# A change to a kernel

A Trainium2 kernel in raw Bass. Each change is traced through the code before it is run; then its result is given, and at the end why.

## The inputs

From the reference program:

~~~python
kernel_name = 'mk_gps_d1_gnn_r16_1ee476'
~~~

The reference program's inputs, by name, type and shape:

~~~text
x: float32 [625, 512]
src: int32 [10000]
dst: int32 [10000]
edge_type_2: int32 [10000]
L0_gnn_basis1: float32 [30, 512, 512]
L0_gnn_att1: float32 [2, 30]
L0_gnn_gate_w1: float32 [2, 512, 1]
L0_gnn_root1: float32 [512, 512]
L0_gnn_bias1: float32 [512]
L0_gnn_basis2: float32 [30, 512, 512]
L0_gnn_att2: float32 [2, 30]
L0_gnn_gate_w2: float32 [2, 512, 1]
L0_gnn_root2: float32 [512, 512]
L0_gnn_bias2: float32 [512]
L0_mix_w: float32 [256, 512]
L0_mix_Wkqv: float32 [512, 1536]
L0_mix_bkqv: float32 [1536]
L0_mix_Wo: float32 [512, 512]
L0_mix_bo: float32 [512]
L0_mix_W1: float32 [512, 512]
L0_mix_b1: float32 [512]
L0_mix_W2: float32 [512, 512]
L0_mix_b2: float32 [512]
L0_mix_g1: float32 [512]
L0_mix_be1: float32 [512]
L0_mix_g2: float32 [512]
L0_mix_be2: float32 [512]
L0_ffn_Wr_sp: float32 [512, 8]
L0_ffn_br_sp: float32 [8]
L0_ffn_Wr_fq: float32 [512, 8]
L0_ffn_br_fq: float32 [8]
L0_ffn_Ws1: float32 [512, 128]
L0_ffn_bs1: float32 [128]
L0_ffn_Ws2: float32 [128, 512]
L0_ffn_bs2: float32 [512]
L0_ffn_W1_sp: float32 [8, 512, 128]
L0_ffn_b1_sp: float32 [8, 128]
L0_ffn_W2_sp: float32 [8, 128, 512]
L0_ffn_b2_sp: float32 [8, 512]
L0_ffn_W1_fq: float32 [8, 512, 128]
L0_ffn_b1_fq: float32 [8, 128]
L0_ffn_W2_fq: float32 [8, 128, 512]
L0_ffn_b2_fq: float32 [8, 512]
~~~

## The kernel

This version passes the check below. Parts that the changes do not touch are left out, as marked.

~~~python
from contextlib import ExitStack
import concourse.bass as bass
from concourse import mybir
F32, F32R, F16 = mybir.dt.float32, mybir.dt.float32r, mybir.dt.float16
I32, I16 = mybir.dt.int32, mybir.dt.int16
ALU, ACT, AX = mybir.AluOpType, mybir.ActivationFunctionType, mybir.AxisListType
RMAX = bass.bass_isa.ReduceOp.max
NODES, D = 625, 512
NT, TP = 5, 125
NPAD, HALF = 628, 314
KT = D // 128
EDGES, ET, TE = 10000, 80, 125
TB, GROUPS = 4, 80 // 4
CW = 626
CB = CW // 2
REL_KEY = 1000
EXACT = 4096
REL, BASES = 2, 30
GB = 8
NG = (BASES + GB - 1) // GB
QI = 16
CHUNKS = D // QI // 4
PARTS = 2 * CHUNKS * NG
WIDE = 6 * NG
M = 256
E, FF = 8, 128
BANK = 512
def gnn_mix_ffn(nc, x, src, dst, edge_type, basis1, att1, gate_w1, root1, bias1, basis2, att2, gate_w2,
# ... lines 29 to 31 left out
    with ExitStack() as ctx:
        def sem(name):
            return ctx.enter_context(nc.semaphore(name))
        top = [16512]
        def region(size):
            at = top[0]
            top[0] += -(-size // 32) * 32
            assert top[0] <= 229344, top[0]
            return at
        def place(name, shape, dtype, at):
            return nc.alloc_sbuf_tensor_at(name, shape, dtype, offset=-(-at // 32) * 32)
        def own(name, shape, dtype=F32):
            n = {F32: 4, F32R: 4, I32: 4, F16: 2, I16: 2}[dtype]
            for s in shape[1:]:
                n *= s
            return place(name, shape, dtype, region(n))
        ident = own("ident", [128, 128])
        colv = own("colv", [128, 45])
        bias_row = own("bias_row", [128, 6, D])
        gate_hi = own("gate_hi", [128, 2, KT, REL], F32R)
        gate_lo = own("gate_lo", [128, 2, KT, REL], F32R)
# ... lines 53 to 71 left out
        KB628, KB512 = KT * NPAD * 4, NT * D * 4
        counts = own("counts", [TP, NT, REL * CW], I16)
        r_ring = region(4 * 8192)
        r_split = region(4 * 8192)
        stag = own("stag", [128, 2, D])
        r_wraw = region(KT * REL * D * 4)
        r_raw = region(2 * KT * D * 4)
        r_ht = region(2 * KB628)
        r_h1t = region(KB512)
        r_u = region(2 * KB512)
        r_cf = region(NT * CW * 4)
        r_extra = region(18720)
        ring = [place(f"ring{i}", [128, 4 * D], F32, r_ring + i * 8192) for i in range(8)]
        xa = place("xa", [TP, NT, D], F32, r_u)
        xn = place("xn", [TP, NT, D], F32, r_h1t)
        xn2 = place("xn2", [TP, NT, D], F32, r_extra)
        gate_rows = place("gate_rows", [REL, 2, D], F32, r_wraw)
        att_rep = place("att_rep", [REL, 2, BASES * QI], F32, r_wraw + 8448)
        att_rows = place("att_rows", [REL, 2, BASES], F32, r_wraw + 8192)
        row_vec = place("row_vec", [45, 128], F32, r_wraw + 4096)
        oh_n = place("oh_n", [TE, 2 * TB, CW], F16, r_cf)
        oh_m = place("oh_m", [TE, 2 * TB, REL * TE], F16, r_raw + 8192)
        zeros = place("zeros", [TE, TE], F16, r_cf + 2 * TB * CW * 2)
        xt_tmp = [place(f"xt_tmp{i}", [128, KT, TP], F32, r_raw + 12288 + i * 2016) for i in range(2)]
        o = r_u + KB512
        iota_n = place("iota_n", [TE, CW], F16, o)
        iota_m = place("iota_m", [TE, REL * TE], F16, o + 1280)
        keys = place("keys", [TE, 2, ET], F32, o + 2528)
        key_m = place("key_m", [TE, NT, ET], F32, o + 3200)
        edge_i = place("edge_i", [ET, 3, TE], I32, o + 4800)
        edge_f = place("edge_f", [ET, 3, TE], F32, o + 6304)
        key_r = place("key_r", [ET, TE], F32, o + 7808)
        o += 8320
        mnmx = place("mnmx", [ET, 2], F32, o)
        tile_id = place("tile_id", [ET, 2, NT], F32, o + 32)
        tile_ii = place("tile_ii", [ET, 2, NT], I32, o + 96)
        node_lo = place("node_lo", [ET, NT], F32, o + 160)
        in_lo = place("in_lo", [ET, NT], F32, o + 192)
        in_hi = place("in_hi", [ET, NT], F32, o + 224)
        bound = place("bound", [ET, 2, NT], F32, o + 256)
        bound_all = place("bound_all", [ET, 2, NT], F32, o + 320)
        range_f = place("range_f", [1, 3, NT], F32, o + 384)
        mean_acc = place("mean_acc", [TP, 2, NT], F32, o + 448)
        square_acc = place("square_acc", [TP, 2, NT], F32, o + 512)
        minus_mean = place("minus_mean", [TP, 2, NT], F32, o + 576)
        shift = place("shift", [TP, 2, NT], F32, o + 640)
        rstd_x = place("rstd_x", [TP, 2, NT], F32, o + 704)
        w_raw = place("w_raw", [128, KT, REL, D], F32, r_wraw)
        piece_raw = [place(f"piece_raw{i}", [128, KT, D], F32, r_raw + i * KT * D * 4) for i in range(2)]
        piece_hi = [place(f"piece_hi{i}", [128, KT, D], F32R, a) for i, a in
                    enumerate((r_split, r_split + 16384, r_wraw))]
# ... lines 123 to 130 left out
        u_lo = [place(f"u_lo{l}", [TP, NT, D], F32R, a) for l, a in enumerate((r_extra, r_ring + KB512))]
        cf = place("cf", [TP, NT, CW], F32R, r_cf)
        row_tmp = place("row_tmp", [TP, 2, D], F32, r_extra + 14336)
        gate_row = place("gate_row", [REL, NPAD], F32, r_extra + 10240)
# ... lines 135 to 137 left out
        v = place("v", [TP, NT, D], F32, r_u + KB512)
        kp = place("kp", [TP, NT, M], F32, r_cf)
        qpt = place("qpt", [128, 2, NPAD], F32, r_cf + 5120)
        wt_hi = place("wt_hi", [128, KT, M], F32R, r_extra + 10240)
        wt_lo = place("wt_lo", [128, KT, M], F32R, r_extra + 10240 + 4096)
# ... lines 143 to 183 left out
        XR = 3
# ... lines 185 to 194 left out
        ps = ctx.enter_context(nc.psum_tensor("ps", [128, 8, BANK], F32))
        rel_dram = [nc.dram_tensor(f"rel_dram{l}", (KT, REL, CHUNKS, QI, D), F32, kind="Internal").ap()
                    for l in range(2)]
        route_dram = nc.dram_tensor("route_dram", (2 * E, NPAD), F32, kind="Internal").ap()
        edges_in, x_in, rows_in, smalls_in = sem("edges_in"), sem("x_in"), sem("rows_in"), sem("smalls_in")
# ... lines 200 to 233 left out
        feat_mm, feat_exp, feat_ready, qp_t, qpt_ready = (
            sem("feat_mm"), sem("feat_exp"), sem("feat_ready"), sem("qp_t"), sem("qpt_ready"))
        v_mm, v_ready, kv_mm, kv_hi_done, kv_ready, ksum_ready, kvw_mm, kvw_hi_done, kvw_ready, qp_hi_done, qp_ready, d_mm, rec_ready = (
            sem("v_mm"), sem("v_ready"), sem("kv_mm"), sem("kv_hi_done"), sem("kv_ready"), sem("ksum_ready"), sem("kvw_mm"), sem("kvw_hi_done"),
            sem("kvw_ready"), sem("qp_hi_done"), sem("qp_ready"), sem("d_mm"), sem("rec_ready"))
# ... lines 239 to 250 left out
        NX = 2 * E + 1
        HIDDEN = [(0, 0), (1, 0), (0, 1), (1, 1)] + [(e, h) for e in range(2, NX) for h in range(2)]
        HID_AT = {eh: n for n, eh in enumerate(HIDDEN)}
        HB = 6
        ex_split, ex_used, hid_mm, hid_ready, hg_ready, ffn_mm, final_ready = (
            sem("ex_split"), sem("ex_used"), sem("hid_mm"), sem("hid_ready"), sem("hg_ready"), sem("ffn_mm"), sem("final_ready"))
        dve_own, pool_own = sem("dve_own"), sem("pool_own")
        basis_rows = [b.rearrange("b (c q t) o -> c b q (t o)", q=QI, t=KT) for b in (basis1, basis2)]
        LOADED = {"k": 0, "q": 1, "v": 2, "Wo": 3, "W1": 4, "W2": 5, "root1": 6, "root2": 7}
        ORDER = ["k", "q", "v", "Wo", "W1", "W2", "rel1_0", "root1", "rel1_1", "rel2_0", "root2", "rel2_1"]
        PIECE = {name: n for n, name in enumerate(ORDER)}
        SPLIT_OF_LOAD = [PIECE[name] for name in LOADED]
        def piece(name):
            s = PIECE[name]
            return s, piece_hi[s % 2 if s else 2], piece_lo[s % 2 if s else 2]
# ... lines 266 to 274 left out
        BACK = [(0, 2), (2, 4), (4, 8), (8, 16)]
        C_G1, C_BE1, C_G2, C_BE2, C_BK, C_B1, C_EXP = 0, 4, 8, 12, 16, 24, 28
        AGG = [0, 1, 2, 5, 6]
        UB = [7, 4, 3]
        LB = [7, 4]
        def u_bank(i):
            return LB[i % 2] if i < 2 * NT else (3, 4, 7)[(i - 2 * NT) % 3]
        COUNT_BANK = [[0, 1], [2, 7]]
        def basis_turn(i):
            if i < WIDE:
                return i % 8, i // 8 + 1
            return i % 4, (WIDE - 1 - i % 4) // 8 + 1 + (i - WIDE) // 4 + 1
        def rel_bank(ch):
            return 3 + ch % 2 if ch < 2 * CHUNKS - 2 else 3
        block = ctx.enter_context(nc.Block())
        @block.sync
        def _(sp):
            def load_part(i):
                ch, g = divmod(i, NG)
                nb = min(GB, BASES - g * GB)
                slot, _ = basis_turn(i)
                if i >= WIDE:
                    sp.wait_ge(basis_used, i - 4 + 1)
                elif i >= 8:
                    sp.wait_ge(basis_used, i - 8 + 1)
                sp.dma_start(ring[slot][0:nb * QI, :], basis_rows[ch // CHUNKS][ch % CHUNKS, g * GB:g * GB + nb]
                             ).then_inc(basis_in[slot], 16)
            def store_chunk(ch):
                sp.wait_ge(rel_evac, ch + 1)
                sp.dma_start(rel_dram[ch // CHUNKS][:, :, ch % CHUNKS].rearrange("t r q n -> (t r) q n"),
                             stag[:, ch % 2, :]).then_inc(rel_out[ch % 2], 16)
            def read_relations(l):
                for s in rel_out:
                    sp.wait_ge(s, 16 * (CHUNKS // 2) * (l + 1))
                if l == 0:
                    sp.wait_ge(piece_used, PIECE["k"] + 1)
                else:
                    sp.wait_ge(split_done, PIECE["rel1_1"] + 1)
                for t in range(KT):
                    sp.dma_start(w_raw[:, t, :, :], rel_dram[l][t].rearrange("r c q n -> (c q) r n")
                                 ).then_inc(rel_back[t], 16)
            def load_piece(name):
                n = LOADED[name]
                if n >= 2:
                    sp.wait_ge(split_done, SPLIT_OF_LOAD[n - 2] + 1)
                for s in piece_src[name]:
                    sp.dma_start(piece_raw[n % 2][:, :, :], s).then_inc(raw_in[n % 2], 16)
            for k, a in enumerate((src, dst, edge_type)):
                sp.dma_start(edge_i[:, k, :], a.rearrange("(t e) -> t e", e=TE)).then_inc(edges_in, 16)
            for l, a in enumerate((att1, att2)):
                sp.dma_start(att_rows[:, l, :], a).then_inc(att_in, 16)
# ... lines 326 to 342 left out
            for n, a in enumerate((bias1, bias2, bkqv[2 * D:3 * D], bo, b2, bs2)):
                sp.dma_start(bias_row[:, n, :], a.partition_broadcast(128)).then_inc(smalls_in, 16)
            between = {24: [(load_piece, "q")], 27: [(load_piece, "v")], 30: [(load_piece, "Wo")],
                       34: [(load_piece, "W1")], 40: [(load_piece, "W2")], 39: [(read_relations, 0)],
# ... lines 347 to 368 left out
            def load_expert(e):
                if e == 0:
                    sp.wait_ge(split_done, PIECE["root2"] + 1)
                if e >= XR:
                    sp.wait_ge(ex_split, e - XR + 1)
                sp.dma_start(ex_raw[:, e % XR, 0, :].rearrange("p (t f) -> p t f", t=KT),
                             ex_w1[e].rearrange("(p t) f -> p t f", p=128)).then_inc(ex_in[e % XR], 16)
                sp.dma_start(ex_raw[:, e % XR, 1, :], ex_w2[e]).then_inc(ex_in[e % XR], 16)
# ... lines 377 to 396 left out
        def _(pool):
            n = [0]
            def own_step(ins):
                ins.then_inc(pool_own, 1)
                n[0] += 1
                pool.wait_ge(pool_own, n[0])
# ... lines 403 to 422 left out
            pool.partition_all_reduce(bound_all[:].rearrange("p a j -> p (a j)"),
                                      bound[:].rearrange("p a j -> p (a j)"), ET, RMAX).then_inc(bound_max, 1)
            for a in (xt_hi, xt_lo):
                pool.memset(a[:, :, NODES:NPAD].bitcast(F32), 0.0).then_inc(consts_ready, 1)
            for k in range(2):
                pool.wait_ge(mean_sum, k + 1)
                pool.tensor_scalar(minus_mean[:, k, :], mean_acc[:, k, :], -1.0 / D, None, ALU.mult).then_inc(minus_mean_ready, 1)
                pool.wait_ge(square_sum, k + 1)
                own_step(pool.tensor_scalar(rstd_x[:, k, :], square_acc[:, k, :], 1.0 / D, 1e-5, ALU.mult, ALU.add))
                own_step(pool.tensor_tensor(rstd_x[:, k, :], rstd_x[:, k, :], neg_half_pow[:], ALU.pow))
                pool.tensor_tensor(shift[:, k, :], minus_mean[:, k, :], rstd_x[:, k, :], ALU.mult).then_inc(rstd_ready, 1)
            def power(k, t):
                pool.wait_ge(var_ready, k)
                pool.tensor_tensor(rstd[:, t:t + 1], veps[:, t:t + 1], neg_half_pow[:, t:t + 1], ALU.pow).then_inc(rstd_ready, 1)
# ... lines 437 to 475 left out
            for t in range(NT):
                pool.wait_ge(yn_ready, t + 1)
                pool.tensor_tensor(y[:, t, :], y[:, t, :], bias_row[0:TP, 4, :], ALU.add).then_inc(y_plus_b, 1)
            split("W2")
            split("rel1_0")
# ... lines 481 to 483 left out
            for t in range(NT):
                pool.wait_ge(xm_ready, t + 1)
                pool.tensor_tensor(y[:, t, :], y[:, t, :], x_again[:, t, :], ALU.add).then_inc(xm_plus_x, 1)
            split("rel2_0")
            split("root2")
# ... lines 489 to 496 left out
            def split_expert(e):
                pool.wait_ge(ex_hi_done, e + 1)
                raw, hi, lo = ex_raw[:, e % XR], ex_hi[:, e % 4], ex_lo[:, e % 4]
                pool.tensor_tensor(lo, raw, hi.bitcast(F32), ALU.subtract).then_inc(ex_split, 1)
            split_expert(0)
            split_expert(1)
            for t in range(NT):
                power(NT + t + 1, t)
                pool.wait_ge(rstd_ready, 2 + NT + t + 1)
                pool.tensor_scalar(x1_shift[:, t:t + 1], stat[:, t, 0:1], rstd[:, t:t + 1], -1.0, ALU.mult, ALU.mult
                                   ).then_inc(x1_shift_ready, 1)
            split_expert(2)
# ... lines 509 to 515 left out
            for e in range(4, NX):
                split_expert(e)
                t = e - 5
                if 0 <= t < NT:
                    pool.wait_ge(x1n_ready, t + 1)
                    pool.tensor_tensor(x1[:, t, :], x1[:, t, :], bias_row[0:TP, 5, :], ALU.add).then_inc(x1_plus_b, 1)
        @block.vector
        def _(dve):
            n = [0]
            def own_step(ins):
                ins.then_inc(dve_own, 1)
                n[0] += 1
                dve.wait_ge(dve_own, n[0])
            def stats(source, t):
                own_step(dve.bn_stats(bn[:, t, :], source))
                own_step(dve.bn_aggr(stat[:, t, :], bn[:, t, :]))
            def add_eps(t):
                dve.tensor_scalar(veps[:, t:t + 1], stat[:, t, 1:2], 1e-5, None, ALU.add).then_inc(var_ready, 1)
            def normalise(target, source, t):
                return dve.tensor_scalar(target, source, stat[:, t, 0:1], rstd[:, t:t + 1], ALU.subtract, ALU.mult)
            dve.wait_ge(iotas_ready, 4)
            own_step(dve.tensor_scalar(tile_id[:], tile_id[:], 1.0 / TB, -(TB - 1.0) / (2 * TB), ALU.mult, ALU.add))
            own_step(dve.tensor_copy(tile_ii[:], tile_id[:]))
            own_step(dve.tensor_copy(tile_id[:], tile_ii[:]))
            own_step(dve.tensor_scalar(tile_id[:, 0, :], tile_id[:, 0, :], -1.0, float(GROUPS), ALU.mult, ALU.add))
            own_step(dve.tensor_scalar(tile_id[:, 1, :], tile_id[:, 1, :], 1.0, None, ALU.add))
            dve.wait_ge(edges_in, 48)
            own_step(dve.tensor_copy(edge_f[:], edge_i[:]))
            own_step(dve.tensor_scalar(key_r[:], edge_f[:, 2, :], 0.0, float(REL_KEY), ALU.not_equal, ALU.mult))
            dve.tensor_tensor(key_r[:], key_r[:], edge_f[:, 1, :], ALU.add).then_inc(key_ready, 1)
            dve.tensor_reduce(mnmx[:, 0:1], edge_f[:, 1, :], AX.X, ALU.min).then_inc(dve_own, 1)
            n[0] += 1
            own_step(dve.tensor_reduce(mnmx[:, 1:2], edge_f[:, 1, :], AX.X, ALU.max))
            own_step(dve.tensor_scalar(mnmx[:, 0:1], mnmx[:, 0:1], -(TP - 1.0), None, ALU.add))
            own_step(dve.tensor_scalar(in_hi[:], node_lo[:], mnmx[:, 1:2], None, ALU.is_le))
            own_step(dve.tensor_scalar(in_lo[:], node_lo[:], mnmx[:, 0:1], None, ALU.is_ge))
            own_step(dve.tensor_tensor(in_lo[:], in_lo[:], in_hi[:], ALU.mult))
            own_step(dve.tensor_tensor(bound[:, 0, :], tile_id[:, 0, :], in_lo[:], ALU.mult))
            dve.tensor_tensor(bound[:, 1, :], tile_id[:, 1, :], in_lo[:], ALU.mult).then_inc(bound_ready, 1)
            dve.wait_ge(keys_t, 1)
            own_step(dve.tensor_copy(keys[:].rearrange("p a t -> p (a t)"), ps[0:TE, 6, 0:2 * ET]))
            for j in range(NT):
                dve.tensor_scalar(key_m[:, j, :], keys[:, 1, :], float(-TP * j), None, ALU.add).then_inc(dve_own, 1)
                n[0] += 1
            dve.wait_ge(dve_own, n[0])
            dve.wait_ge(ident_ready, 1)
            dve.tensor_reduce(sel_q[:], ident[:].rearrange("p (b q) -> p q b", b=GB), AX.X, ALU.add).then_inc(dve_own, 1)
            n[0] += 1
            sel_q_made = n[0]
            dve.wait_ge(bound_max, 1)
            own_step(dve.tensor_scalar(range_f[:, 1, :], bound_all[0:1, 1, :], 1.0, None, ALU.max))
            own_step(dve.tensor_scalar(range_f[:, 0, :], bound_all[0:1, 0, :], -1.0, float(GROUPS), ALU.mult, ALU.add))
            own_step(dve.tensor_scalar(bound_all[0:1, 0, :], range_f[:, 1, :], -1.0, None, ALU.add))
            own_step(dve.tensor_tensor(range_f[:, 0, :], range_f[:, 0, :], bound_all[0:1, 0, :], ALU.min))
            own_step(dve.tensor_tensor(range_f[:, 2, :], range_f[:, 1, :], range_f[:, 0, :], ALU.subtract))
            dve.tensor_copy(range_i[:], range_f[:]).then_inc(range_ready, 1)
            dve.wait_ge(range_ready, 1)
            turn = dve.alloc_register("turn")
            dve.reg_mov(turn, 0)
            for j in range(NT):
                lo = dve.value_load(range_i[0:1, 0, j:j + 1], min_val=0, max_val=GROUPS - 1)
                hi = dve.value_load(range_i[0:1, 1, j:j + 1], min_val=1, max_val=GROUPS)
                with dve.Fori(lo, hi) as group:
                    dve.reg_add(turn, turn, 1)
                    k = dve.snap(turn)
                    dve.wait_ge(group_used, k)
                    s = k % 2
                    for h in range(TB):
                        dve.tensor_scalar(oh_n[:, bass.ds(TB * s + h, 1), :], iota_n[:], keys[:, 0, bass.ds(TB * group + h, 1)],
                                          None, ALU.is_equal)
                        last = dve.tensor_scalar(oh_m[:, bass.ds(TB * s + h, 1), :], iota_m[:],
                                                 key_m[:, j, bass.ds(TB * group + h, 1)], None, ALU.is_equal)
                    last.then_inc(one_hot, 1)
                if j == 0:
                    dve.wait_ge(dve_own, sel_q_made)
                    dve.wait_ge(att_col_ready, 2)
                    a = sel_att[:].rearrange("p l g r q -> p (l g r) q")
                    dve.tensor_tensor(a, att_col[:].rearrange("p l g r -> p (l g r)").unsqueeze(2).to_broadcast([128, 2 * NG * REL, QI]),
                                      sel_q[:].unsqueeze(1).to_broadcast([128, 2 * NG * REL, QI]), ALU.mult).then_inc(sel_ready, 1)
                    dve.wait_ge(gate_w_hi, 1)
                    gate_ps = ps[:, 5, 64:64 + 2 * KT * REL]
                    dve.tensor_tensor(gate_lo[:].rearrange("p l t r -> p (l t r)"), gate_ps,
                                      gate_hi[:].rearrange("p l t r -> p (l t r)").bitcast(F32), ALU.subtract).then_inc(gate_w_ready, 1)
                if j == 2:
                    for c in range(2):
                        dve.wait_ge(wt_hi_done, c + 1)
                        dve.tensor_tensor(wt_lo[:, 2 * c:2 * c + 2, :], ps[:, 5 + c, :].rearrange("p (t m) -> p t m", t=2),
                                          wt_hi[:, 2 * c:2 * c + 2, :].bitcast(F32), ALU.subtract).then_inc(wt_ready, 1)
            def halves(b):
                return ps[:, b:b + 2, 0:HALF]
            def in_halves(ap):
                return ap.rearrange("p (h m) -> p h m", h=2)
            def project(z):
                for c in range(KT):
                    i = KT * z + c
                    dve.wait_ge(kq_hi_done, i + 1)
                    dve.scalar_tensor_tensor(out=in_halves(kq_lo[:, c, :]), in0=halves((0, 5)[c % 2]),
                                             scalar=colv[:, C_BK + i:C_BK + i + 1],
                                             in1=in_halves(kq_hi[:, c, :]).bitcast(F32),
                                             op0=ALU.add, op1=ALU.subtract).then_inc(kq_ready, 1)
                dve.wait_ge(xd_mm, z + 1)
                dve.tensor_copy(xd[:], ps[0:TP, 2, 0:NT]).then_inc(xd_ready, 1)
                for t in range(NT):
                    i = NT * z + t
                    dve.wait_ge(feat_exp, i + 1)
                    if z == 0:
                        dve.tensor_scalar(kp[:, t, :], feat[:, i % 2, :], 1.0 / 16, None, ALU.mult).then_inc(feat_ready, 1)
                    else:
                        dve.tensor_scalar(feat[:, i % 2, :], feat[:, i % 2, :], 1.0 / 16, None, ALU.mult).then_inc(feat_ready, 1)
                        if t == 0:
                            own_step(dve.memset(qpt[:, :, NODES:NPAD], 0.0))
                        dve.wait_ge(qp_t, t + 1)
                        dve.tensor_copy(qpt[:, :, t * TP:(t + 1) * TP],
                                        ps[:, (0, 1)[t % 2], 0:2 * TP].rearrange("p (c m) -> p c m", c=2)).then_inc(qpt_ready, 1)
            project(0)
            dve.wait_ge(count_bound, 1)
            own_step(dve.tensor_reduce(count_max[0:1, 0:1], count_max[0:1, :], AX.X, ALU.max))
            own_step(dve.tensor_scalar(count_max[0:1, 1:2], count_max[0:1, 0:1], float(EXACT), None, ALU.is_gt))
            dve.tensor_copy(many_i[:], count_max[0:1, 1:2]).then_inc(many_ready, 1)
            project(1)
            for t in range(NT):
                dve.wait_ge(v_mm, t + 1)
                dve.wait_ge(smalls_in, 16 * 6)
                dve.tensor_tensor(v[:, t, :], ps[0:TP, (6, 5)[t % 2], :], bias_row[0:TP, 2, :], ALU.add).then_inc(v_ready, 1)
            dve.wait_ge(qp_hi_done, 1)
            dve.tensor_tensor(qp_lo, qpt[:], qp_hi.bitcast(F32), ALU.subtract).then_inc(qp_ready, 1)
            dve.wait_ge(kv_mm, 1)
            dve.tensor_copy(ksum[:], ps[:, 2, 8:10]).then_inc(ksum_ready, 1)
            dve.wait_ge(kv_hi_done, 1)
            dve.tensor_tensor(kvt_lo[:].rearrange("p (b c) m -> p b (c m)", b=2), ps[:, 0:2, :],
                              kvt_hi[:].rearrange("p (b c) m -> p b (c m)", b=2).bitcast(F32), ALU.subtract).then_inc(kv_ready, 1)
            dve.wait_ge(d_mm, 1)
            own_step(dve.tensor_scalar(rec[:], ps[0:TP, 2, 16:16 + NT], 1e-8, None, ALU.add))
            dve.reciprocal(rec[:], rec[:]).then_inc(rec_ready, 1)
            dve.wait_ge(kvw_hi_done, 1)
            dve.tensor_tensor(kvw_lo[:], ps[:, 5:7, :], kvw_hi[:].bitcast(F32), ALU.subtract).then_inc(kvw_ready, 1)
            dve.wait_ge(rec_ready, 1)
            def normalise_y(t):
                dve.wait_ge(rstd_ready, 2 + t + 1)
                if t >= 2:
                    dve.wait_ge(h2_t, t - 1)
                normalise(yn[:, t % 2, :], y[:, t, :], t).then_inc(yn_ready, 1)
            for t in range(NT):
                dve.wait_ge(wo_mm, t + 1)
                own_step(dve.scalar_tensor_tensor(out=y[:, t, :], in0=ps[0:TP, AGG[t], :], scalar=rec[:, t:t + 1],
                                                  in1=bias_row[0:TP, 3, :], op0=ALU.mult, op1=ALU.add))
                own_step(dve.tensor_tensor(y[:, t, :], y[:, t, :], v[:, t, :], ALU.add))
                stats(y[:, t, :], t)
                add_eps(t)
                if t in (1, 2):
                    normalise_y(t - 1)
            normalise_y(2)
            normalise_y(3)
            for t in range(NT):
                dve.wait_ge(h2_hi_done, t + 1)
                dve.tensor_tensor(h2t_lo[:, :, t * TP:(t + 1) * TP], h2_tmp[t % 2][:], h2t_hi[:, :, t * TP:(t + 1) * TP].bitcast(F32),
                                  ALU.subtract).then_inc(h2t_ready, 1)
                if t == 1:
                    normalise_y(4)
            for c in range(KT):
                dve.wait_ge(act_done, c + 1)
                own_step(dve.tensor_copy(act_hi[:, c, :], act_tmp[:, c % 2, :]))
                dve.tensor_tensor(act_lo[:, c, :], act_tmp[:, c % 2, :], act_hi[:, c, :].bitcast(F32), ALU.subtract).then_inc(act_ready, 1)
            def rest_of_transposed(i, t):
                dve.wait_ge(hT_hi, i + 1)
                dve.tensor_tensor(ht_lo[:, :, t * TP:(t + 1) * TP], ps[:, LB[t % 2], 0:KT * TP].rearrange("p (t m) -> p t m", t=KT),
                                  ht_hi[:, :, t * TP:(t + 1) * TP].bitcast(F32), ALU.subtract).then_inc(hT_ready, 1)
            for t in range(NT):
                dve.wait_ge(w2_mm, t + 1)
                dve.wait_ge(y_plus_b, t + 1)
                dve.tensor_tensor(y[:, t, :], ps[0:TP, AGG[t], :], y[:, t, :], ALU.add).then_inc(xm_ready, 1)
                rest_of_transposed(t, t)
            many = dve.value_load(many_i[0:1, 0:1], min_val=0, max_val=1)
            def messages(l):
                dve.wait_ge(gates_ready, l + 1)
                for r in range(REL):
                    a = 2 * l + r
                    for t in range(NT):
                        i = a * NT + t
                        dve.wait_ge(u_hi_done, i + 1)
                        dve.scalar_tensor_tensor(out=u_lo[l][:, t, :], in0=ps[0:TP, u_bank(i), :], scalar=gates[:, t, r:r + 1],
                                                 in1=u_hi[l][:, t, :].bitcast(F32), op0=ALU.mult, op1=ALU.subtract).then_inc(u_ready, 1)
                    with dve.If(many):
                        dve.wait_ge(cf_ready, (a + 1) * NT)
                        last = dve.tensor_tensor(cf[:], counts[:, :, r * CW:(r + 1) * CW], cf[:].bitcast(F32), ALU.subtract)
                        last.then_inc(rest_ready, 1)
                        dve.wait_ge(rest_used, a + 1)
                        dve.tensor_copy(cf[:], counts[:, :, r * CW:(r + 1) * CW]).then_inc(rest_ready, 1)
            messages(0)
            for t in range(NT):
                dve.wait_ge(agg_done, t + 1)
                if t >= 2:
                    dve.wait_ge(hT_t, NT + t - 1)
                dve.tensor_tensor(row_tmp[:, t % 2, :], ps[0:TP, AGG[t], :], bias_row[0:TP, 0, :], ALU.add).then_inc(h_added, 1)
                if t >= 2:
                    rest_of_transposed(NT + t - 2, t - 2)
# ... lines 712 to 714 left out
            def x1_of(t):
                dve.wait_ge(agg_done, NT + t + 1)
                dve.wait_ge(xm_plus_x, t + 1)
                if t == 0:
                    dve.wait_ge(split_done, PIECE["rel2_1"] + 1)
                own_step(dve.tensor_tensor(x1[:, t, :], ps[0:TP, AGG[t], :], y[:, t, :], ALU.add))
                stats(x1[:, t, :], t)
                add_eps(t)
            def x1_rest(t):
                dve.wait_ge(x1_hi_done, t + 1)
                dve.tensor_tensor(x1t_lo[:, :, t * TP:(t + 1) * TP], ps[:, AGG[t], 0:KT * TP].rearrange("p (t m) -> p t m", t=KT),
                                  x1t_hi[:, :, t * TP:(t + 1) * TP].bitcast(F32), ALU.subtract).then_inc(x1t_ready, 1)
# ... lines 727 to 754 left out
            def over(ap):
                return ap.rearrange("p t b -> p (t b)").unsqueeze(2).to_broadcast([TP, 2 * NT, E])
            def flat(a):
                return a[:].rearrange("p t b e -> p (t b) e")
# ... lines 759 to 766 left out
            own_step(dve.reciprocal(gate_p[:], denom[:]))
            dve.tensor_tensor(flat(route), flat(route), over(gate_p[:]), ALU.mult).then_inc(route_ready, 1)
            own_step(dve.memset(route_t[:, NODES:NPAD], 0.0))
            dve.wait_ge(route_tr, 1)
# ... lines 771 to 776 left out
            for t in range(NT):
                dve.wait_ge(ffn_mm, t + 1)
                dve.wait_ge(x1_plus_b, t + 1)
                if t >= 2:
                    dve.wait_ge(stored[t % 2], 16 * (t // 2))
                dve.tensor_tensor(final[:, t % 2, :], ps[0:TP, AGG[t], :], x1[:, t, :], ALU.add).then_inc(final_ready, 1)
        @block.scalar
        def _(act):
            def halves(b):
                return ps[:, b:b + 2, 0:HALF]
            def in_halves(ap):
                return ap.rearrange("p (h m) -> p h m", h=2)
            def evac_relation(ch):
                act.wait_ge(rel_sum, ch + 1)
                if ch >= 2:
                    act.wait_ge(rel_out[ch % 2], 16 * (ch // 2))
                act.activation(stag[:, ch % 2, :], ps[:, rel_bank(ch), :], ACT.Copy).then_inc(rel_evac, 1)
# ... lines 794 to 821 left out
            def read_counts(j):
                act.wait_ge(count_mm, j + 1)
                for r in range(REL):
                    for h in range(2):
                        i = (j * REL + r) * 2 + h
                        last = act.activation(counts[:, j, r * CW + h * CB:r * CW + (h + 1) * CB], ps[0:TP, COUNT_BANK[r][h], 0:CB],
                                              ACT.Copy, accum_out=count_acc[:, i:i + 1])
                last.then_inc(count_ready, 1)
            def scaled(target, bank, column_g, column_b):
                for c in range(KT):
                    last = act.activation(target[:, c, :], ps[:, bank, c * TP:(c + 1) * TP], ACT.Identity,
                                          bias=colv[:, column_b + c:column_b + c + 1], scale=colv[:, column_g + c:column_g + c + 1])
                return last
            def scale_xt(t):
                act.wait_ge(xt_t, t + 1)
                if t >= 2:
                    act.wait_ge(xt_ready, t - 1)
                if t == 0:
                    act.wait_ge(cols_ready, 1)
                scaled(xt_tmp[t % 2], 5 + t % 2, C_G1, C_BE1).then_inc(xt_scaled, 1)
                act.wait_ge(xt_scaled, t + 1)
                act.activation(xt_hi[:, :, t * TP:(t + 1) * TP], xt_tmp[t % 2][:], ACT.Copy).then_inc(xt_hi_done, 1)
# ... lines 844 to 867 left out
            def project(z):
                for c in range(KT):
# ... lines 870 to 875 left out
                    if z and c == 0:
                        act.wait_ge(feat_mm, NT)
                    act.activation(in_halves(kq_hi[:, c, :]), halves((0, 5)[c % 2]), ACT.Identity, bias=bias).then_inc(kq_hi_done, 1)
                evac_relation(6 + z)
                act.wait_ge(xd_ready, z + 1)
                for t in range(NT):
                    i = NT * z + t
                    act.wait_ge(feat_mm, i + 1)
                    if i >= 2:
                        if i >= NT + 2:
# ... lines 886 to 919 left out
            def split_transposed(i, t):
                act.wait_ge(hT_t, i + 1)
                act.activation(ht_hi[:, :, t * TP:(t + 1) * TP], ps[:, LB[t % 2], 0:KT * TP].rearrange("p (t m) -> p t m", t=KT),
                               ACT.Copy).then_inc(hT_hi, 1)
# ... lines 924 to 927 left out
            def messages(l):
# ... lines 929 to 933 left out
                for r in range(REL):
                    a = 2 * l + r
                    for t in range(NT):
# ... lines 937 to 941 left out
                        i = a * NT + t
                        act.activation(cf[:, t, :], counts[:, t, r * CW:(r + 1) * CW], ACT.Copy).then_inc(cf_ready, 1)
                        act.wait_ge(u_mm, i + 1)
                        act.activation(u_hi[l][:, t, :], ps[0:TP, u_bank(i), :], ACT.Copy, scale=gates[:, t, r:r + 1]).then_inc(u_hi_done, 1)
# ... lines 946 to 956 left out
            def expert_hi(e):
                act.wait_ge(ex_in[e % XR], 32 * (e // XR + 1))
                if e < 4:
                    act.wait_ge(piece_used, len(ORDER))
                else:
                    act.wait_ge(ex_used, e - 3)
                act.activation(ex_hi[:, e % 4], ex_raw[:, e % XR], ACT.Copy).then_inc(ex_hi_done, 1)
            def normalise_x1(t):
                act.wait_ge(x1_shift_ready, t + 1)
                if t >= 2:
                    act.wait_ge(x1_t, t - 1)
                act.activation(x1n[:, t % 2, :], x1[:, t, :], ACT.Identity, bias=x1_shift[:, t:t + 1],
                               scale=rstd[:, t:t + 1]).then_inc(x1n_ready, 1)
            def split_x1t(t):
                act.wait_ge(x1_t, t + 1)
                if t == 0:
                    act.wait_ge(u_mm, 4 * NT)
                act.activation(x1t_hi[:, :, t * TP:(t + 1) * TP], ps[:, AGG[t], 0:KT * TP].rearrange("p (t m) -> p t m", t=KT),
                               ACT.Copy).then_inc(x1_hi_done, 1)
            def gelu(n_th):
                e, _ = HIDDEN[n_th]
                act.wait_ge(hid_mm, n_th + 1)
                if n_th >= HB:
                    before_e, before_h = HIDDEN[n_th - HB]
                    act.wait_ge(hg_ready, 2 * before_e + before_h + 1)
                act.activation(hid[:, n_th % HB, :], ps[:, UB[n_th % 3], 0:HALF], ACT.Gelu,
                               bias=colv[:, C_EXP + e:C_EXP + e + 1]).then_inc(hid_ready, 1)
# ... lines 984 to 1008 left out
        def _(pe):
            def mm3(target, a_hi, a_lo, b_hi, b_lo, first, last, skip=False):
                pe.matmul(target, a_hi, b_hi, start=first, stop=False, skip_group_check=skip)
                pe.matmul(target, a_hi, b_lo, start=False, stop=False, skip_group_check=skip)
                return pe.matmul(target, a_lo, b_hi, start=False, stop=last, skip_group_check=skip)
# ... lines 1014 to 1032 left out
            pe.wait_ge(key_ready, 1)
            pe.transpose(ps[0:TE, 6, 0:ET], edge_f[:, 0, :], ident[0:ET, 0:ET])
            pe.transpose(ps[0:TE, 6, ET:2 * ET], key_r[:], ident[0:ET, 0:ET]).then_inc(keys_t, 1)
            pe.wait_ge(att_ready, 1)
            for l in range(2):
# ... lines 1038 to 1051 left out
            def turn_xt(t):
                pe.wait_ge(xn2_ready, t + 1)
                if t >= 2:
                    pe.wait_ge(xt_scaled, t - 1)
                else:
                    pe.wait_ge(wt_ready, t + 1)
                for c in range(KT):
                    last = pe.transpose(ps[:, 5 + t % 2, c * TP:(c + 1) * TP], xn2[:, t, c * 128:(c + 1) * 128], ident[0:TP, 0:TP])
                last.then_inc(xt_t, 1)
            pe.wait_ge(range_ready, 1)
            pe.wait_ge(consts_ready, 5)
            turn, all_used = pe.alloc_register("turn"), pe.alloc_register("all_used")
            pe.reg_mov(turn, 0)
            pe.sem_inc(group_used, 2)
            for j in range(NT):
                groups = pe.value_load(range_i[0:1, 2, j:j + 1], min_val=1, max_val=GROUPS)
                if j:
                    pe.wait_ge(count_ready, j)
                for b in COUNT_BANK[0] + COUNT_BANK[1]:
                    pe.matmul(ps[0:TP, b, 0:2], zeros[:], iota_n[:, 0:2], start=True, stop=False, skip_group_check=True)
                with pe.Fori(0, groups) as _group:
                    pe.reg_add(turn, turn, 1)
                    k = pe.snap(turn)
                    pe.wait_ge(one_hot, k)
                    s = k % 2
                    for u in range(TB):
                        for r in range(REL):
                            for h in range(2):
                                last = pe.matmul(ps[0:TP, COUNT_BANK[r][h], 0:CB],
                                                 oh_m[:, bass.ds(TB * s + u, 1), r * TE:(r + 1) * TE],
                                                 oh_n[:, bass.ds(TB * s + u, 1), CB * h:CB * (h + 1)],
                                                 start=False, stop=False, skip_group_check=True)
                    last.then_inc(group_used, 1)
                pe.reg_add(all_used, turn, 2)
                pe.wait_ge(group_used, pe.snap(all_used))
                pe.sem_inc(count_mm, 1)
                if j == 0:
                    pe.wait_ge(sel_ready, 1)
                if j == 1:
                    pe.wait_ge(w_in, 16)
                    pe.wait_ge(gate_w_ready, 1)
                    pe.wait_ge(cols_ready, 1)
                    for c in range(2):
                        for t in range(2):
                            for m in range(2):
                                o = t * M + m * 128
                                last = pe.transpose(ps[:, 5 + c, o:o + 128], w_nat[:, m, (2 * c + t) * 128:(2 * c + t + 1) * 128], ident[:])
                        last.then_inc(wt_t, 1)
                if j == 3:
# ... lines 1101 to 1112 left out
            def project(z):
# ... lines 1114 to 1144 left out
                for t in range(NT):
# ... lines 1146 to 1148 left out
                    for k in range(KT):
                        last = mm3(ps[0:TP, (5, 6)[t % 2], 0:M], kq_hi[:, k, t * TP:(t + 1) * TP], kq_lo[:, k, t * TP:(t + 1) * TP],
                                   wt_hi[:, k, :], wt_lo[:, k, :], k == 0, k == KT - 1)
                    last.then_inc(feat_mm, 1)
                    if t in ((1, 3), (0, 2, 4))[z]:
                        relation_parts(1)
                    if z and t:
                        turn_features(t - 1)
            def half_norm(z, c):
                pe.wait_ge(sq_ready, KT * z + c + 1)
                if z and c == 0:
                    pe.wait_ge(xd_ready, 1)
                for t in range(NT):
                    last = pe.matmul(ps[0:TP, 2, t:t + 1], square[:, t * TP:(t + 1) * TP], neg_half[:], start=(c == 0 and t == 0),
                                     stop=(c == KT - 1 and t == NT - 1), skip_group_check=True)
                last.then_inc(sq_used, 1)
                if c == KT - 1:
                    pe.wait_ge(sq_used, KT * (z + 1))
                    pe.sem_inc(xd_mm, 1)
            def turn_features(t):
                pe.wait_ge(feat_ready, NT + t + 1)
                if t >= 2:
                    pe.wait_ge(qpt_ready, t - 1)
                for m in range(2):
                    last = pe.transpose(ps[:, (0, 1)[t % 2], m * TP:(m + 1) * TP], feat[:, (NT + t) % 2, m * 128:(m + 1) * 128],
                                        ident[0:TP, 0:TP])
                last.then_inc(qp_t, 1)
# ... lines 1176 to 1180 left out
            for t in range(NT):
                if t >= 2:
                    pe.wait_ge(v_ready, t - 1)
                for k in range(KT):
                    last = mm3(ps[0:TP, (6, 5)[t % 2], :], xt_hi[:, k, t * TP:(t + 1) * TP], xt_lo[:, k, t * TP:(t + 1) * TP],
# ... lines 1186 to 1191 left out
            pe.sem_inc(piece_used, 1)
            pe.wait_ge(v_ready, NT)
            pe.wait_ge(qpt_ready, NT)
            pe.wait_ge(feat_ready, NT)
# ... lines 1196 to 1263 left out
            def turn_layer_input(t, rows):
                for c in range(KT):
                    last = pe.transpose(ps[:, LB[t % 2], c * TP:(c + 1) * TP], rows.rearrange("p (i t) -> p t i", t=KT)[:, c],
                                        ident[0:TP, 0:TP])
                last.then_inc(hT_t, 1)
            def turn_xn(t):
                if t >= 2:
                    pe.wait_ge(hT_ready, t - 1)
                elif t == 0:
                    pe.wait_ge(xn_ready, NT)
                    pe.wait_ge(h2_scaled, NT)
                else:
                    pe.wait_ge(rel_evac, 2 * CHUNKS - 2)
                turn_layer_input(t, xn[:, t, :])
# ... lines 1278 to 1294 left out
                def messages_tile(r, t, p_hi, p_lo):
                    i = (2 * l + r) * NT + t
                    if l == 0 and i >= 2:
                        pe.wait_ge(u_ready, i - 1)
                    if l == 1 and i >= 2 * NT + 3:
                        pe.wait_ge(u_ready, i - 2)
                    for c in range(KT):
                        last = mm3(ps[0:TP, u_bank(i), :], ht_hi[:, c, t * TP:(t + 1) * TP], ht_lo[:, c, t * TP:(t + 1) * TP],
                                   p_hi[:, c, :], p_lo[:, c, :], c == 0, c == KT - 1)
                    last.then_inc(u_mm, 1)
# ... lines 1305 to 1326 left out
                def turn_gates():
                    pe.wait_ge(gate_row_ready, l + 1)
                    for t in range(NT):
                        last = pe.transpose(ps[0:TP, 2, t * REL:(t + 1) * REL], gate_row[:, t * TP:(t + 1) * TP], ident[0:REL, 0:REL])
                    last.then_inc(gate_t, 1)
# ... lines 1332 to 1352 left out
                    def apply_counts(t, tiles, close):
                        for m in tiles:
                            for u in (u_hi[l], u_lo[l]):
                                last = pe.matmul(ps[0:TP, AGG[t], :], cf[:, m, t * TP:(t + 1) * TP], u[:, m, :], start=False,
                                                 stop=close and m == NT - 1 and u is u_lo[l])
                        return last
# ... lines 1359 to 1384 left out
            def turn_h(t):
                pe.wait_ge(h_relu, t + 1)
                if t >= 2:
                    pe.wait_ge(hT_ready, NT + t - 1)
                turn_layer_input(t, row_tmp[:, t % 2, :])
# ... lines 1390 to 1392 left out
            def turn_x1(t):
                pe.wait_ge(x1n_ready, t + 1)
                for c in range(KT):
                    last = pe.transpose(ps[:, AGG[t], c * TP:(c + 1) * TP], x1n[:, t % 2, :].rearrange("p (f t) -> p t f", t=KT)[:, c],
                                        ident[0:TP, 0:TP])
                last.then_inc(x1_t, 1)
            def router(h):
                pe.wait_ge(router_w_ready, 1)
                pe.wait_ge(x1t_ready, (3, NT)[h])
                for c in range(KT):
                    last = mm3(ps[0:2 * E, h, 0:HALF], router_hi[:, c, :], router_lo[:, c, :], x1t_hi[:, c, h * HALF:(h + 1) * HALF],
                               x1t_lo[:, c, h * HALF:(h + 1) * HALF], c == 0, c == KT - 1)
                return last
            def hidden(n_th):
                e, h = HIDDEN[n_th]
                pe.wait_ge(ex_split, e + 1)
                if n_th >= 3:
                    pe.wait_ge(hid_ready, n_th - 2)
                else:
                    pe.wait_ge(u_ready, 4 * NT)
                for k in range(KT):
                    last = mm3(ps[:, UB[n_th % 3], 0:HALF], ex_hi[:, e % 4, 0, k * FF:(k + 1) * FF], ex_lo[:, e % 4, 0, k * FF:(k + 1) * FF],
                               x1t_hi[:, k, h * HALF:(h + 1) * HALF], x1t_lo[:, k, h * HALF:(h + 1) * HALF], k == 0, k == KT - 1)
                last.then_inc(hid_mm, 1)
# ... lines 1417 to 1450 left out
_INS = ['x', 'src', 'dst', 'edge_type_2', 'L0_gnn_basis1', 'L0_gnn_att1', 'L0_gnn_gate_w1', 'L0_gnn_root1',
# ... lines 1452 to 1457 left out
_OUTS = [((NODES, D), 'float32')]
def kernel(**inputs):
# ... lines 1460 to 1465 left out
    for name in _INS:
        a = _np.ascontiguousarray(inputs[name])
        arrays[f"in_{name}_dram"] = a
        args.append(nc.dram_tensor(f"in_{name}_dram", a.shape, _mybir.dt.from_np(a.dtype), kind="ExternalInput").ap())
    for i, (shape, dtype) in enumerate(_OUTS):
        dt = _mybir.dt.from_np(_np.dtype(dtype))
        args.append(nc.dram_tensor(f"out_{i}_dram", shape, dt, kind="ExternalOutput").ap())
# ... lines 1473 to 1476 left out
~~~

## The check

Each version is built for the chip and then run in the instruction-level simulator with its race detector on. The run must end, and the outputs must be finite and agree with the reference within bounds. A version can fail by a data race, a semaphore race, a deadlock, NaN or inf, wrong values, a read of memory that it has not written, or a refusal by the build. The simulator fills memory that was never written with NaN and refuses most reads of bytes that still belong to an earlier tile.

## Change 1, to the kernel above

~~~diff
--- before.py
+++ after.py
@@ -89,15 +89,15 @@
         att_rep = place("att_rep", [REL, 2, BASES * QI], F32, r_wraw + 8448)
         att_rows = place("att_rows", [REL, 2, BASES], F32, r_wraw + 8192)
         row_vec = place("row_vec", [45, 128], F32, r_wraw + 4096)
-        oh_n = place("oh_n", [TE, 2 * TB, CW], F16, r_cf)
-        oh_m = place("oh_m", [TE, 2 * TB, REL * TE], F16, r_raw + 8192)
+        oh_n = place("oh_n", [TE, 2, TB, CW], F16, r_cf)
+        oh_m = place("oh_m", [TE, 2, TB, REL * TE], F16, r_raw + 8192)
         zeros = place("zeros", [TE, TE], F16, r_cf + 2 * TB * CW * 2)
         xt_tmp = [place(f"xt_tmp{i}", [128, KT, TP], F32, r_raw + 12288 + i * 2016) for i in range(2)]
         o = r_u + KB512
         iota_n = place("iota_n", [TE, CW], F16, o)
         iota_m = place("iota_m", [TE, REL * TE], F16, o + 1280)
-        keys = place("keys", [TE, 2, ET], F32, o + 2528)
-        key_m = place("key_m", [TE, NT, ET], F32, o + 3200)
+        keys = place("keys", [TE, 2, GROUPS, TB], F32, o + 2528)
+        key_m = place("key_m", [TE, NT, GROUPS, TB], F32, o + 3200)
         edge_i = place("edge_i", [ET, 3, TE], I32, o + 4800)
         edge_f = place("edge_f", [ET, 3, TE], F32, o + 6304)
         key_r = place("key_r", [ET, TE], F32, o + 7808)
@@ -553,9 +553,9 @@
             own_step(dve.tensor_tensor(bound[:, 0, :], tile_id[:, 0, :], in_lo[:], ALU.mult))
             dve.tensor_tensor(bound[:, 1, :], tile_id[:, 1, :], in_lo[:], ALU.mult).then_inc(bound_ready, 1)
             dve.wait_ge(keys_t, 1)
-            own_step(dve.tensor_copy(keys[:].rearrange("p a t -> p (a t)"), ps[0:TE, 6, 0:2 * ET]))
+            own_step(dve.tensor_copy(keys[:].rearrange("p a g t -> p (a g t)"), ps[0:TE, 6, 0:2 * ET]))
             for j in range(NT):
-                dve.tensor_scalar(key_m[:, j, :], keys[:, 1, :], float(-TP * j), None, ALU.add).then_inc(dve_own, 1)
+                dve.tensor_scalar(key_m[:, j], keys[:, 1], float(-TP * j), None, ALU.add).then_inc(dve_own, 1)
                 n[0] += 1
             dve.wait_ge(dve_own, n[0])
             dve.wait_ge(ident_ready, 1)
@@ -581,10 +581,10 @@
                     dve.wait_ge(group_used, k)
                     s = k % 2
                     for h in range(TB):
-                        dve.tensor_scalar(oh_n[:, bass.ds(TB * s + h, 1), :], iota_n[:], keys[:, 0, bass.ds(TB * group + h, 1)],
+                        dve.tensor_scalar(oh_n[:, bass.ds(s, 1), h, :], iota_n[:], keys[:, 0, bass.ds(group, 1), h],
                                           None, ALU.is_equal)
-                        last = dve.tensor_scalar(oh_m[:, bass.ds(TB * s + h, 1), :], iota_m[:],
-                                                 key_m[:, j, bass.ds(TB * group + h, 1)], None, ALU.is_equal)
+                        last = dve.tensor_scalar(oh_m[:, bass.ds(s, 1), h, :], iota_m[:],
+                                                 key_m[:, j, bass.ds(group, 1), h], None, ALU.is_equal)
                     last.then_inc(one_hot, 1)
                 if j == 0:
                     dve.wait_ge(dve_own, sel_q_made)
@@ -637,6 +637,11 @@
                 dve.wait_ge(v_mm, t + 1)
                 dve.wait_ge(smalls_in, 16 * 6)
                 dve.tensor_tensor(v[:, t, :], ps[0:TP, (6, 5)[t % 2], :], bias_row[0:TP, 2, :], ALU.add).then_inc(v_ready, 1)
+            dve.wait_ge(v_ready, NT)
+            dve.wait_ge(feat_mm, 2 * NT)
+            for t in range(NT):
+                dve.tensor_tensor(y[:, t, :], v[:, t, :], bias_row[0:TP, 3, :], ALU.add).then_inc(dve_own, 1)
+                n[0] += 1
             dve.wait_ge(qp_hi_done, 1)
             dve.tensor_tensor(qp_lo, qpt[:], qp_hi.bitcast(F32), ALU.subtract).then_inc(qp_ready, 1)
             dve.wait_ge(kv_mm, 1)
@@ -650,6 +655,7 @@
             dve.wait_ge(kvw_hi_done, 1)
             dve.tensor_tensor(kvw_lo[:], ps[:, 5:7, :], kvw_hi[:].bitcast(F32), ALU.subtract).then_inc(kvw_ready, 1)
             dve.wait_ge(rec_ready, 1)
+            dve.wait_ge(dve_own, n[0])
             def normalise_y(t):
                 dve.wait_ge(rstd_ready, 2 + t + 1)
                 if t >= 2:
@@ -658,8 +664,7 @@
             for t in range(NT):
                 dve.wait_ge(wo_mm, t + 1)
                 own_step(dve.scalar_tensor_tensor(out=y[:, t, :], in0=ps[0:TP, AGG[t], :], scalar=rec[:, t:t + 1],
-                                                  in1=bias_row[0:TP, 3, :], op0=ALU.mult, op1=ALU.add))
-                own_step(dve.tensor_tensor(y[:, t, :], y[:, t, :], v[:, t, :], ALU.add))
+                                                  in1=y[:, t, :], op0=ALU.mult, op1=ALU.add))
                 stats(y[:, t, :], t)
                 add_eps(t)
                 if t in (1, 2):
@@ -1078,8 +1083,8 @@
                         for r in range(REL):
                             for h in range(2):
                                 last = pe.matmul(ps[0:TP, COUNT_BANK[r][h], 0:CB],
-                                                 oh_m[:, bass.ds(TB * s + u, 1), r * TE:(r + 1) * TE],
-                                                 oh_n[:, bass.ds(TB * s + u, 1), CB * h:CB * (h + 1)],
+                                                 oh_m[:, bass.ds(s, 1), u, r * TE:(r + 1) * TE],
+                                                 oh_n[:, bass.ds(s, 1), u, CB * h:CB * (h + 1)],
                                                  start=False, stop=False, skip_group_check=True)
                     last.then_inc(group_used, 1)
                 pe.reg_add(all_used, turn, 2)
~~~

### Trace

1. The hunks in order, without judgement.
 - `oh_n` and `oh_m` go from `[TE, 2 * TB, ..]` to `[TE, 2, TB, ..]`. `keys` and `key_m` get `GROUPS, TB` in place of `ET`. Offsets are unchanged.
 - The `keys` copy from PSUM bank 6 and the `key_m` subtraction use the new dims.
 - The one-hot loop on the vector engine indexes by `bass.ds(s, 1), h` and `bass.ds(group, 1), h`.
 - After the `v` loop come two waits (`v_ready` at NT, `feat_mm` at 2 * NT) and five adds `y = v + bias_row[3]`, counted on `dve_own`.
 - After `rec_ready` there is a new wait on `dve_own`.
 - In the `wo_mm` loop `in1` becomes `y[:, t, :]`, and the separate add of `v` goes, with its own `own_step` wait.
 - The count matmuls take the new indices.

2. Do the reshaped buffers keep their bytes? TB = 4, GROUPS = 20 and ET = 80, so GROUPS * TB = ET. `keys` is 2 * 80 * 4 = 640 bytes per partition before and after. `key_m` is 5 * 80 * 4 = 1600 both times, from o + 3200 to o + 4800, where `edge_i` starts. `oh_n` is 8 * 626 * 2 = 10016 bytes, and `zeros` still starts at `r_cf + 2 * TB * CW * 2` = r_cf + 10016. `oh_m` is 8 * 250 * 2 = 4000 bytes from r_raw + 8192, ending at 12192, below `xt_tmp` at 12288. No buffer moves.

3. Does the copy into `keys` land the same? `"p a g t -> p (a g t)"` has 160 elements, matching `ps[0:TE, 6, 0:2 * ET]`. Edge tile number g * 4 + t lies at the same flat place as before. `key_m[:, j]` and `keys[:, 1]` are both [125, 20, 4], contiguous. The tile order is preserved, and the `own_step` on the copy still precedes the `key_m` reads.

4. Do the dynamic indices name the same elements? First trip with k = 1: s = 1. Old slot for h = 0 was 4 * 1 + 0 = 4; new is [1, 0], flat 4. For h = 3 both are 7. Next trip, k = 2, s = 0: slots 0 to 3 both ways. A middle group 7 with h = 2: old column 30, new [7, 2], flat 30. Last group 19 with h = 3: 79 both ways. The register range is 0 to 19 for a dim of 20 and 0 to 1 for a dim of 2, so nothing exceeds its dim.

5. Are the operand shapes still legal? `keys[:, 0, bass.ds(group, 1), h]` drops two integer dims and leaves [125, 1], the same per-partition scalar as before. `oh_n[:, bass.ds(s, 1), h, :]` is [125, 1, 626], as before. The Trainium skill's vector engine page allows a [P, 1] scalar operand. On the matmul side `oh_m[:, bass.ds(s, 1), u, r * TE:(r + 1) * TE]` is [125, 1, 125] and the `oh_n` slice is [125, 1, 313], as before. Reader and writer use the same slot formula. `one_hot` and `group_used` counts per group are untouched: one increment each. This half of the diff is arithmetic on offsets only.

6. Can the two new waits be met? `v_ready` is incremented once per t in the loop just above, so NT = 5 arrives with no other engine needed beyond the `v_mm` already waited. `feat_mm` gets one increment per t in each `project(z)`, 10 in all. `project(1)` on the vector engine has already waited `feat_exp` up to 10. The scalar engine's projection loop prints `act.wait_ge(feat_mm, i + 1)` ahead of the feature work, so the tenth matmul signal precedes the matching `feat_exp`; the intervening lines are left out. Neither wait asks for a later instruction of the vector engine, so no cycle arises from them.

7. Are the operands of the five adds written? `v` is written by the vector engine itself; the skill warns that a same-engine read after write needs a semaphore, and `dve.wait_ge(v_ready, NT)` supplies it. `bias_row[0:TP, 3, :]` is the fourth load on `smalls_in`; `dve.wait_ge(smalls_in, 16 * 6)` ran in the `v` loop and is the wait that already guards the `bias_row` reads. Shapes are [125, 512] for all three, start partition 0, SBUF F32. All inputs are in place.

8. Is `y` safe to write this early? Before, `y[:, t, :]` was first written after `wo_mm`; now it is written before `qp_lo`, `kv` and `kvw`. The placement of `y` stands in left-out lines, so overlaps must be weighed from lifetimes. Candidates that die before the new point: `xt_hi` and `xt_lo`, read by the `v` matmuls, finished once `v_mm` reached 5; `kq_hi`, `kq_lo` and `wt_*`, read by the feature matmuls, closed by `dve.wait_ge(feat_mm, 2 * NT)`; `feat`, whose last transposes the vector engine saw through `qp_t` at 5. `square` is closed by `xd_mm` at 2.

9. Could `y` share bytes with something written later, such as `qp_hi`, `qp_lo` or `kvt_*`? `y` must live beside much: `v` (r_u + KB512), `xn` (r_h1t), `cf` (r_cf), `u_lo[0]` and `row_tmp` (r_extra), the pieces in r_raw and r_split, and `w_raw`. The printed regions are therefore mostly excluded, including r_cf, which holds `qpt` and `kp` at this time. What remains is an own buffer or the bytes of the transposed inputs or projections. The explicit `feat_mm` wait fits an overlay of the latter. Whether `qp_hi` sits on the same bytes cannot be read from the printed lines, so a race stays possible but has no line in support.

10. Is the read of `y` in the `wo_mm` loop ordered? The five adds raise `dve_own` by 5 and n by 5. The following `own_step` on `rec` waits n including them, and `dve.wait_ge(dve_own, n[0])` before the loop repeats it. All increments on `dve_own` come from the vector engine and the wait asks the full total, so no subset meets it. n stays in step, since every added increment adds 1.

11. Is the in-place form right? `out` and `in1` are the same `y[:, t, :]` element for element; `in0` is `ps[0:TP, AGG[t], :]`, the only PSUM tensor, and `rec` is a [125, 1] scalar. One PSUM input is legal. The result is ps * rec + (v + bias3), against the old (ps * rec + bias3) + v: the same sum in another order, a rounding difference in fp32. The removed add carried one `own_step`; the remaining one still waits before `stats(y[:, t, :], t)`. Later readers of `y` wait as before.

12. Does the earlier read of `v` leave anything hanging? `v` is no longer read after the adds, so later writers of r_u have only more slack. On the neighbours: `qp_lo` and `ksum` come later by five adds, while the other engines simply wait on `qp_ready` and `ksum_ready`.

13. Weighing: the index half is byte-identical and the arithmetic half is ordered. The riskiest access is the early write of `y`, guarded by `dve.wait_ge(feat_mm, 2 * NT)` and `dve.wait_ge(v_ready, NT)`; its remaining doubt is the unprinted placement, where a fault would be a data race. The forecast is a pass.

Verdict before the run: it passes the check (chance of passing: 74 in 100).

### Result

The version passed the check.

## Why change 1 passed

A near version failed with a data race:

~~~text
RaceCondition: Single-core race (core 0)
READ(v_137) without proper synchronization with prior op WRITE(v_137) which is DVE instruction #258, but this READ is only synchronized with DVE instructions through #257.
Prior Instruction I-1660 : DVE TensorTensor wait:S[smalls_in]>=96 out=[dt.float32@v_137_set+1536:[[2560, 125], [1, 512]]] in=[dt.float32@ps_set+2560:[[4096, 125], [1, 512]], dt.float32@bias_row_51_set+1024:[[3072, 125], [1, 512]]] op=AluOpType.add  update:S[v_ready]++1
[cut]
~~~

From that version to this one:

~~~diff
--- before.py
+++ after.py
@@ -638,4 +638,6 @@
                 dve.wait_ge(smalls_in, 16 * 6)
                 dve.tensor_tensor(v[:, t, :], ps[0:TP, (6, 5)[t % 2], :], bias_row[0:TP, 2, :], ALU.add).then_inc(v_ready, 1)
+            dve.wait_ge(v_ready, NT)
+            dve.wait_ge(feat_mm, 2 * NT)
             for t in range(NT):
                 dve.tensor_tensor(y[:, t, :], v[:, t, :], bias_row[0:TP, 3, :], ALU.add).then_inc(dve_own, 1)
~~~

The weak spot is the new add, which reads `v[:, t, :]` on the same engine that has just written it. The deciding rule comes from the Trainium skill's vector engine page: program order does not make a same-engine read after write safe, and a semaphore does. The message applies that rule.

In the near version the prior write is at `v_137_set+1536`. 1536 / 512 = 3, so it is the t = 3 write, from `ps_set+2560`, bank 5, matching `(6, 5)[t % 2]`.

"Only synchronized with DVE instructions through #257" fits the printed code. For t = 4 the tensor engine runs `pe.wait_ge(v_ready, t - 1)`, which is 3. So when `dve.wait_ge(v_mm, t + 1)` sees 5, only the t = 0, 1 and 2 writes are covered. Writes 3 and 4 have no wait. The reader is cut, but is likely the add `y[:, t, :], v[:, t, :]` at t = 3.

`dve.wait_ge(v_ready, NT)` asks for all five increments, each attached to its write, and closes this.

In the original kernel the vector engine read `v` only after `wo_mm`, behind `pe.wait_ge(v_ready, NT)` and later handshakes. The same near diff adds `dve.wait_ge(feat_mm, 2 * NT)`; what it alone prevents was not run.

On a chip. No chip run of this version is shown, and a pass in the simulator leaves that open.

The trace in hindsight. The forecast was right. Step 7 decided it: it named the same-engine read after write of `v` and closed it with `dve.wait_ge(v_ready, NT)`, the line the near version lacks. Step 13 instead ranked the early write of `y` as riskiest; the near run fails on `v`.

Step 12 says too much: that `v` is no longer read after the adds holds for the printed vector-engine lines only, since `pe.wait_ge(v_ready, NT)` stands before left-out tensor-engine lines that may still read `v`. Step 9 rested on a guess about where `y` lies, since its placement is left out, and step 6 on partly left-out scalar-engine lines. The pass settles for the simulator that the early write of `y` meets no unordered access and that both waits are met. It does not show which bytes `feat_mm` guards.

To carry over. When an add is moved up next to the loop that writes its input on the vector engine, check for a wait on the full count of those writes. A wait on another engine's semaphore may cover only the earlier ones, here three of five.
